# A change to a kernel

A Trainium2 kernel in Tile. Each change is traced through the code before it is run; then its result is given, and at the end why.

## The inputs

From the reference program:

~~~python
kernel_name = 'mk_cond_resid_d2_seqx_r4_6ac99e'
_drawn_inputs = setup_inputs
def setup_inputs(seed: int=0):
    np.random.seed(seed)
    _w = jnp.asarray
    def _rec_inputs():
        import jax
        import jax.numpy as jnp
        _rk = jax.random.key(seed)
        x = -0.000125 + 0.9999 * jax.random.normal(jax.random.fold_in(_rk, 1), (16, 256, 256), jnp.float32)
        _lenS = 256 - jax.random.randint(jax.random.fold_in(_rk, 7), (16,), 0, max(1, 256 // 4) + 1, jnp.int32)
        _lenS2 = 256 - jax.random.randint(jax.random.fold_in(_rk, 8), (16,), 0, max(1, 256 // 4) + 1, jnp.int32)
        cond_1024 = jax.random.uniform(jax.random.fold_in(_rk, 11), (16, 256), jnp.float32, 0.0, 0.999927)
        return (x, cond_1024)
    x, cond_1024 = _rec_inputs()
    def _L0_cond_setup():
        import jax, jax.numpy as jnp
        import numpy as np
        DT = 0.001
        key = jax.random.key(seed)
        k1, k2 = jax.random.split(key)
        inputs = jax.random.normal(k1, (16, 512, 256), dtype=jnp.float32)
        initial_state = jax.random.uniform(k2, (16, 256), dtype=jnp.float32)
        return {'inputs': inputs, 'initial_state': initial_state}
    _L0_cond_all = _L0_cond_setup()
    _L0_cond_in = {k: v for k, v in _L0_cond_all.items() if k in ()}
    del _L0_cond_all
    def _L1_cond_setup():
        import jax, jax.numpy as jnp
        import numpy as np
        D, HS, HE, E, K = (256, 512, 256, 8, 2)
        B, T = (4, 256)
        N_SHARED = 1
        key = jax.random.key(seed)
        ks = jax.random.split(key, 9)
        g = lambda k, shape, s: jax.random.normal(k, shape, jnp.float32) * s
        return {'x': g(ks[0], (B, T, D), 1.0), 't_emb': g(ks[1], (B, D), 1.0), 'router_W': g(ks[2], (2 * D, E), 0.01), 'router_bias': jnp.zeros((E,), jnp.float32), 'w1': g(ks[3], (D, HS), 0.02), 'w3': g(ks[4], (D, HS), 0.02), 'w2': g(ks[5], (HS, D), 0.02), 'W1e': g(ks[6], (E, D, HE), 0.02), 'W2e': g(ks[7], (E, HE, D), 0.02)}
    _L1_cond_all = _L1_cond_setup()
    _L1_cond_in = {k: v for k, v in _L1_cond_all.items() if k in ('router_W', 'router_bias', 'w1', 'w3', 'w2', 'W1e', 'W2e')}
    del _L1_cond_all
    return {'x': x, 'cond_1024': cond_1024, 'L1_cond_router_W': _L1_cond_in['router_W'], 'L1_cond_router_bias': _L1_cond_in['router_bias'], 'L1_cond_w1': _L1_cond_in['w1'], 'L1_cond_w3': _L1_cond_in['w3'], 'L1_cond_w2': _L1_cond_in['w2'], 'L1_cond_W1e': _L1_cond_in['W1e'], 'L1_cond_W2e': _L1_cond_in['W2e']}
def setup_inputs(seed=0):
    import zlib
    import numpy as np
    out = dict(_drawn_inputs(seed))
    spreads = {'L1_cond_router_bias': (0.0, 0.646)}
    factors = {'L1_cond_router_W': 5.024, 'L1_cond_W1e': 4.891, 'L1_cond_W2e': 4.037}
    for name, (base, spread) in spreads.items():
        noise = np.random.default_rng([zlib.crc32(name.encode()), seed]).standard_normal(out[name].shape)
        drawn = base * np.exp(spread * noise) if base else spread * noise
        out[name] = jnp.asarray(drawn.astype(out[name].dtype))
    for name, factor in factors.items():
        out[name] = (out[name] * factor).astype(out[name].dtype)
    return out
~~~

## The kernel

This version passes the check below. Lines that stand in the diff are not repeated here, as marked.

~~~python
from contextlib import ExitStack
import numpy as np
import concourse.bass as bass
import concourse.tile as tile
from concourse import mybir
from concourse.ap import dram_disjoint_views
from concourse.bass import ts
from concourse.masks import make_identity
from concourse._compat import with_exitstack
F32 = mybir.dt.float32
BF16 = mybir.dt.bfloat16
I32 = mybir.dt.int32
AF = mybir.ActivationFunctionType
ALU = mybir.AluOpType
AX = mybir.AxisListType
PSUM = bass.MemoryType.PSUM
DRAM = bass.MemoryType.DRAM
PE = mybir.EngineType.PE
SP = mybir.EngineType.SP
ACT = mybir.EngineType.Activation
DT = 0.001
SPIKE = float(np.float32(1.0) / np.float32(DT))
THIRD = float(np.float32(1.0) / np.float32(3.0))
BIG = 3.0e38
LOWEST = -87.0
P = 128
# ... lines 27 to 33 stand in the diff
    tc: tile.TileContext,
    x: bass.AP,
    cond: bass.AP,
    router_w: bass.AP,
    router_b: bass.AP,
    w1: bass.AP,
    w3: bass.AP,
    w2: bass.AP,
    w1e: bass.AP,
    w2e: bass.AP,
    out: bass.AP,
):
    nc = tc.nc
    B, T, D = x.shape
    HS = w1.shape[1]
    E, _, HE = w1e.shape
    NT = B * T
    KD = D // P
    KH = HE // P
# ... lines 53 to 64 stand in the diff
    tmp = ctx.enter_context(tc.tile_pool(name="tmp", bufs=1))
    rt = ctx.enter_context(tc.tile_pool(name="rt", bufs=2))
# ... lines 67 to 87 stand in the diff
    nc.scalar.dma_start(out=rw_n, in_=router_w.rearrange("(k p) e -> p k e", p=P))
    rb = const.tile([P, E], F32)
    nc.scalar.dma_start(out=rb, in_=router_b.partition_broadcast(P))
    w1_sb = const.tile([P, KD, HS], F32)
# ... lines 92 to 107 stand in the diff
            nc.sync.dma_start(
                out=we_v[:, es, KD + k], in_=w2e[es, ts(k, P), :].rearrange("e p d -> p e d")
# ... lines 110 to 116 stand in the diff
    region = const.tile([P, J, E], F32)
# ... lines 118 to 129 stand in the diff
    nc.gpsimd.memset(before_b, 1.0)
    nc.gpsimd.affine_select(
        out=before_b,
        in_=before_b,
        compare_op=ALU.is_gt,
        fill=0.0,
        base=0,
        pattern=[[1, P]],
        channel_multiplier=-1,
# ... lines 139 to 236 stand in the diff
                nc.tensor.matmul(
                    pl[ts(j, 32), :],
                    lhsT=rw[:, k, :],
                    rhs=x1[:, k, ts(j, P)],
# ... lines 241 to 286 stand in the diff
            nc.tensor.matmul(
                pr[:, d:, :], lhsT=ones_b, rhs=hot[:, : J - d, :], start=False, stop=False
            )
        nc.tensor.matmul(
            pr,
            lhsT=ones_b,
            rhs=counts_b[i % 2][:, None, :].to_broadcast([P, J, E]),
            start=False,
            stop=True,
# ... lines 296 to 394 stand in the diff
    nc.vector.tensor_tensor(ends_i, pcnt, region[:, 0, :], ALU.add)
    FITS = "made on the chip from counts that add up to the number of rows"
    for e in range(E):
        eng, dma = ((SP, nc.sync), (ACT, nc.scalar))[e % 2]
        end = nc.values_load(
            ends_i[0:1, e : e + 1],
            engines=[eng],
            min_val=e * REGION,
# ... lines 403 to 409 stand in the diff
    nblk = const.tile([P, E], F32)
    nc.vector.tensor_copy(nblk, nblk_i)
    ends = const.tile([P, E], F32)
    nc.vector.tensor_tensor_scan(ends, keep[:, 1 : E + 1], nblk, 0.0, ALU.mult, ALU.add)
    past = const.tile([P, E], F32)
    nc.vector.tensor_scalar(past, ends, bidx, None, ALU.is_le)
    which = const.tile([P, 1], F32)
    nc.vector.tensor_reduce(which, past, AX.X, ALU.add)
    nc.vector.tensor_tensor(past, past, nblk, ALU.mult)
    first = const.tile([P, 1], F32)
    nc.vector.tensor_reduce(first, past, AX.X, ALU.add)
    nc.vector.tensor_tensor(first, bidx, first, ALU.subtract)
    nc.vector.tensor_scalar(first, first, float(P), None, ALU.mult)
    table_f = const.tile([P, 2], F32)
# ... lines 424 to 457 stand in the diff
        pt = p_t.tile([P, KD, P], F32, tag="pt", name=f"p{name}")
        for k in range(KD):
            nc.tensor.transpose(pt[:, k, :], src[:, ts(k, P)], ident)
        t = blk.tile([P, KD, P], F32, tag=tag, name=name)
# ... lines 462 to 468 stand in the diff
            engines=[PE],
            min_val=0,
            max_val=(E - 1) * EW,
            skip_runtime_bounds_check_because=FITS,
        )
        block[b]["off"] = off
        xt = block[b].pop("xt")
        ph = p_h.tile([P, HE], F32, tag="ph", name=f"phe_{b}")
        for k in range(KD):
            nc.tensor.matmul(
                ph,
                lhsT=xt[:, k, :],
                rhs=we[:, bass.ds(off + k * HE, HE)],
                start=(k == 0),
                stop=(k == KD - 1),
            )
        hb = blk.tile([P, HE], F32, tag="hb", name=f"hb_{b}")
        nc.scalar.activation(hb, ph, AF.Gelu)
        block[b]["hb"] = hb
    def turn_h(b):
        block[b]["ht"] = turn(block[b].pop("hb"), f"hbt_{b}", "hbt", nc.vector.tensor_copy)
    def down(b):
        off, ht = block[b]["off"], block[b].pop("ht")
        py = p_acc.tile([P, D], F32, tag="acc", name=f"py_{b}")
        for k in range(KH):
            nc.tensor.matmul(
                py,
                lhsT=ht[:, k, :],
                rhs=we[:, bass.ds(off + KD * HE + k * D, D)],
# ... lines 498 to 508 stand in the diff
        if b + AHEAD < NBLK:
            load_block(b + AHEAD)
        if b < NBLK:
            turn_x(b)
        if 0 <= b - 3 < NBLK:
            down(b - 3)
        if 0 <= b - 2 < NBLK:
# ... lines 516 to 558 stand in the diff
    "x",
    "cond_1024",
    "L1_cond_router_W",
    "L1_cond_router_bias",
    "L1_cond_w1",
    "L1_cond_w3",
    "L1_cond_w2",
    "L1_cond_W1e",
    "L1_cond_W2e",
]
def kernel(**inputs):
    import concourse.bacc as _bacc
    import concourse.tile as _tile
    from concourse.bass_utils import run_bass_kernel_spmd as _run
    nc = _bacc.Bacc("TRN2", target_bir_lowering=False, num_devices=1)
    arrays, args = {}, []
    for name in _INS:
        a = np.ascontiguousarray(inputs[name])
        arrays[f"in_{name}_dram"] = a
        args.append(
            nc.dram_tensor(
                f"in_{name}_dram", a.shape, mybir.dt.from_np(a.dtype), kind="ExternalInput"
            ).ap()
        )
    args.append(
        nc.dram_tensor("out_0_dram", inputs["x"].shape, F32, kind="ExternalOutput").ap()
    )
    with _tile.TileContext(nc) as tc:
        kernel_body(tc, *args)
    r = _run(nc, [arrays], core_ids=[0])
    return r.results[0]["out_0_dram"]
~~~

## The check

Each version is built for the chip and then run in the instruction-level simulator with its race detector on. The run must end, and the outputs must be finite and agree with the reference within bounds. A version can fail by a data race, a semaphore race, a deadlock, NaN or inf, wrong values, a read of memory that it has not written, or a refusal by the build. The simulator fills memory that was never written with NaN and refuses most reads of bytes that still belong to an earlier tile. Tile gives a tile its slot at its first write; tiles of one tag take their slots in the order in which the code first writes them, while other ready work may be reordered; a deadlock over slots is found when the kernel is built. The race detector takes semaphore waits and drains, with what follows from them, as order. Queue order serves between TensorE's matmuls and transposes, except in the row-tile case below; on another engine it does not order a compute instruction's write after an earlier compute instruction's read, whatever the distance. It also counts as data races, when nothing orders them, two engines on one PSUM bank and 32-partition quadrant, reads included; two matmuls from different row tiles of one tiling mode into one bank and quadrant; and two Pool instructions in which different Q7 cores both read or both write the same 16 partitions, the cores being counted from each operand's start partition. A wait on an engine's compute instruction covers its earlier compute instructions. Most reads of SBUF or PSUM bytes last written under another tensor's name are refused, padding included.

## Change 1, to the kernel above

~~~diff
--- before.py
+++ after.py
@@ -27,7 +27,6 @@
 N = 512
 SEG = 16
 TOPK = 2
-EARLY = 5
 @with_exitstack
 def kernel_body(
     ctx: ExitStack,
@@ -53,12 +52,14 @@
     KS = HS // P
     NB = N // T
     J = N // P
+    G = KD * NB
     NCHUNK = NT // N
+    NTT = NT // P
     NSEG = T // SEG
     NBLK = NT * TOPK // P + E - 1
     REGION = NT + P
-    SPARE = (E - 1) * P
     EW = KD * HE + KH * D
+    ROW = D + 2
     const = ctx.enter_context(tc.tile_pool(name="const", bufs=1))
     xin = ctx.enter_context(tc.tile_pool(name="xin", bufs=2))
     prep = ctx.enter_context(tc.tile_pool(name="prep", bufs=2))
@@ -67,21 +68,26 @@
     keepp = ctx.enter_context(tc.tile_pool(name="keepp", bufs=NCHUNK))
     hid = ctx.enter_context(tc.tile_pool(name="hid", bufs=2))
     blk = ctx.enter_context(tc.tile_pool(name="blk", bufs=3))
-    gat = ctx.enter_context(tc.tile_pool(name="gat", bufs=12))
+    back = ctx.enter_context(tc.tile_pool(name="back", bufs=2))
     dram = ctx.enter_context(tc.tile_pool(name="dram", bufs=1, space=DRAM))
-    p_h = ctx.enter_context(tc.tile_pool(name="p_h", bufs=4, space=PSUM))
-    p_t = ctx.enter_context(tc.tile_pool(name="p_t", bufs=2, space=PSUM))
+    p_h = ctx.enter_context(tc.tile_pool(name="p_h", bufs=3, space=PSUM))
+    p_t = ctx.enter_context(tc.tile_pool(name="p_t", bufs=3, space=PSUM))
     p_acc = ctx.enter_context(tc.tile_pool(name="p_acc", bufs=2, space=PSUM))
     xf = x.rearrange("b t d -> (b t) d")
     of = out.rearrange("b t d -> (b t) d")
-    xs = dram.tile([E * REGION + SPARE, D], F32, name="xs")
-    ys = dram.tile([NBLK * P, D], F32, name="ys")
-    xs_w = dram_disjoint_views(xs, NT * TOPK // P + E + 1)
-    def load_x(i):
+    xs = dram.tile([E * REGION + P, ROW], F32, name="xs")
+    ys = dram.tile([NT * TOPK, D], F32, name="ys")
+    NPAIR = NT * TOPK // P
+    xs_w = dram_disjoint_views(xs, NPAIR + E + 1)
+    ys_w = dram_disjoint_views(ys, NBLK)
+    def load_x(i, pieces=1):
         xn = xin.tile([P, J, D], F32, tag="xn", name=f"xn_{i}")
-        nc.sync.dma_start(out=xn, in_=xf[ts(i, N), :].rearrange("(j p) d -> p j d", p=P))
+        src = xf[ts(i, N), :].rearrange("(j p) d -> p j d", p=P)
+        for h in range(pieces):
+            js = ts(h, J // pieces)
+            (nc.sync, nc.scalar)[h % 2].dma_start(out=xn[:, js], in_=src[:, js])
         return xn
-    xns = {0: load_x(0)}
+    xns = {0: load_x(0, 2)}
     cond_n = const.tile([B, D], F32)
     nc.scalar.dma_start(out=cond_n, in_=cond)
     rw_n = const.tile([P, 2 * KD, E], F32)
@@ -92,16 +98,15 @@
     w3_sb = const.tile([P, KD, HS], F32)
     w2_sb = const.tile([P, KS, D], F32)
     nc.sync.dma_start(out=w1_sb, in_=w1.rearrange("(k p) h -> p k h", p=P))
-    nc.scalar.dma_start(out=w3_sb, in_=w3.rearrange("(k p) h -> p k h", p=P))
+    nc.sync.dma_start(out=w3_sb, in_=w3.rearrange("(k p) h -> p k h", p=P))
+    xns[1] = load_x(1)
     nc.sync.dma_start(out=w2_sb, in_=w2.rearrange("(s p) d -> p s d", p=P))
-    xns[1] = load_x(1)
     we = const.tile([P, E * EW], F32)
     we_v = we.rearrange("p (e k h) -> p e k h", e=E, h=HE)
-    half = E // 2
-    for g in range(2):
-        es = ts(g, half)
+    def load_experts(g):
+        es = ts(g, 2)
         for k in range(KD):
-            nc.scalar.dma_start(
+            nc.sync.dma_start(
                 out=we_v[:, es, k], in_=w1e[es, ts(k, P), :].rearrange("e p h -> p e h")
             )
         for k in range(KH):
@@ -110,7 +115,7 @@
             )
     ident = const.tile([P, P], F32)
     make_identity(nc, ident)
-    keep = const.tile([P, KD * NB * T], F32)
+    keep = const.tile([P, KD * N], F32)
     nc.gpsimd.memset(keep, 1.0)
     nc.gpsimd.memset(keep.rearrange("p (s q) -> p s q", q=SEG)[:, :, 0:1], 0.0)
     order = const.tile([P, J, E], F32)
@@ -118,12 +123,6 @@
     for e in range(E):
         nc.gpsimd.memset(order[:, :, e : e + 1], float(E - e))
         nc.gpsimd.memset(region[:, :, e : e + 1], float(e * REGION))
-    zero = const.tile([P, D], F32)
-    nc.gpsimd.memset(zero, 0.0)
-    nc.sync.dma_start(
-        out=xs_w[NT * TOPK // P + E][E * REGION :, :].rearrange("(s p) d -> p s d", p=P),
-        in_=zero[:, None, :].to_broadcast([P, E - 1, D]),
-    )
     ones_b = const.tile([P, P], BF16)
     nc.gpsimd.memset(ones_b, 1.0)
     before_b = const.tile([P, P], BF16)
@@ -139,98 +138,150 @@
     )
     bidx_i = const.tile([P, 1], I32)
     nc.gpsimd.iota(bidx_i, pattern=[[0, 1]], base=0, channel_multiplier=1)
+    twice_i = const.tile([P, NTT + 1], I32)
+    nc.gpsimd.iota(twice_i[:, :NTT], pattern=[[2 * P, NTT]], base=0, channel_multiplier=2)
+    nc.gpsimd.iota(twice_i[:, NTT:], pattern=[[0, 1]], base=NT * TOPK, channel_multiplier=0)
+    zero = const.tile([P, ROW], F32)
+    nc.gpsimd.memset(zero, 0.0)
+    nc.gpsimd.tensor_copy(zero[:, D : D + 1], twice_i[:, NTT:])
+    nc.gpsimd.dma_start(out=xs_w[NPAIR + E][E * REGION :, :], in_=zero)
     bidx = const.tile([P, 1], F32)
-    nc.vector.tensor_copy(bidx, bidx_i)
     rw = const.tile([P, 2 * KD, 32], F32)
     nc.vector.memset(rw, 0.0)
-    nc.vector.tensor_copy(rw[:, :, :E], rw_n)
-    cond_t = const.tile([P, KD, B], F32)
-    for k in range(KD):
-        pc = p_t.tile([P, B], F32, tag="pt", name=f"pc_{k}")
-        nc.tensor.transpose(pc, cond_n[:, ts(k, P)], ident[:B, :B])
-        nc.vector.tensor_copy(cond_t[:, k, :], pc)
-    cond_v = cond_t.rearrange("p k (i b) -> p k i b", b=NB)
-    rc = const.tile([P, NCHUNK], F32)
-    prc = p_t.tile([P, NCHUNK], F32, tag="pt", name="prc")
-    for j in range(J):
-        for k in range(KD):
-            nc.tensor.matmul(
-                prc[ts(j, 32), :],
-                lhsT=rw[:, KD + k, :],
-                rhs=cond_v[:, k, :, j * P // T],
-                start=(k == 0),
-                stop=(k == KD - 1),
-            )
-    nc.vector.tensor_copy(rc, prc)
-    counts = const.tile([P, E], F32)
-    nc.vector.memset(counts, 0.0)
     counts_b = [const.tile([P, E], BF16, name=f"counts_b{i}") for i in range(2)]
     nc.vector.memset(counts_b[0], 0.0)
-    NTT = NT // P
     chosen = [const.tile([P, NTT, E], F32, name=f"chosen{q}") for q in range(TOPK)]
-    row_f = [const.tile([P, NTT], F32, name=f"row_f{q}") for q in range(TOPK)]
-    x1s, x1ts, gates = {}, {}, {}
-    shared_done = set()
-    def prepare(i):
+    sig = const.tile([P, NTT, E], F32)
+    x1s, x1ts = {}, {}
+    for i in range(NCHUNK):
+        x1ts[i] = keepp.tile([P, J, ROW], F32, tag="x1t", name=f"x1t_{i}")
+        nc.gpsimd.tensor_copy(x1ts[i][:, :, D], twice_i[:, ts(i, J)])
+    cond_t = const.tile([P, KD, B], F32)
+    rc = const.tile([P, NCHUNK], F32)
+    def turn_cond():
+        for k in range(KD):
+            pc = p_t.tile([P, B], F32, tag="pt", name=f"pc_{k}")
+            nc.tensor.transpose(pc, cond_n[:, ts(k, P)], ident[:B, :B])
+            nc.vector.tensor_copy(cond_t[:, k, :], pc)
+    def cond_logits():
+        nc.vector.tensor_copy(rw[:, :, :E], rw_n)
+        cond_v = cond_t.rearrange("p k (i b) -> p k i b", b=NB)
+        prc = p_t.tile([P, NCHUNK], F32, tag="pt", name="prc")
+        for j in range(J):
+            for k in range(KD):
+                nc.tensor.matmul(
+                    prc[ts(j, 32), :],
+                    lhsT=rw[:, KD + k, :],
+                    rhs=cond_v[:, k, :, j * P // T],
+                    start=(k == 0),
+                    stop=(k == KD - 1),
+                )
+        nc.vector.tensor_copy(rc, prc)
+    def elementwise(i, parts):
         xn = xns.pop(i)
         xt = prep.tile([P, KD, N], F32, tag="xt", name=f"xt_{i}")
-        rates = tmp.tile([P, KD * N], F32, tag="ta", name=f"rates_{i}")
+        rates = tmp.tile([P, KD, N], F32, tag="rates", name=f"rates_{i}")
         for k in range(KD):
             pt = p_t.tile([P, N], F32, tag="pt", name=f"pt_{i}_{k}")
             for j in range(J):
                 nc.tensor.transpose(pt[:, ts(j, P)], xn[:, j, ts(k, P)], ident)
+            nc.scalar.activation(rates[:, k, :], pt, AF.Relu, scale=DT)
             nc.scalar.copy(xt[:, k, :], pt)
         if i + 2 < NCHUNK:
             xns[i + 2] = load_x(i + 2)
-        xt2 = xt.rearrange("p k n -> p (k n)")
-        G = KD * NB
-        nc.vector.tensor_scalar(rates, xt2, 0.0, DT, ALU.max, ALU.mult)
-        yield
-        seg = tmp.tile([P, KD * N], F32, tag="tb", name=f"seg_{i}")
-        nc.vector.tensor_tensor_scan(seg, keep, rates, 0.0, ALU.mult, ALU.add)
-        seg_v = seg.rearrange("p (g s q) -> p g s q", g=G, q=SEG)
-        tot = tmp.tile([P, G, NSEG], F32, tag="tot", name=f"tot_{i}")
-        nc.vector.memset(tot[:, :, 0:1], 0.0)
-        nc.vector.tensor_copy(tot[:, :, 1:NSEG], seg_v[:, :, : NSEG - 1, SEG - 1])
-        base = tmp.tile([P, G * NSEG], F32, tag="base", name=f"base_{i}")
-        nc.vector.tensor_tensor_scan(
-            base, keep[:, : G * NSEG], tot.rearrange("p g s -> p (g s)"), 0.0, ALU.mult, ALU.add
-        )
-        cs = tmp.tile([P, KD * N], F32, tag="ta", name=f"cs_{i}")
-        nc.vector.tensor_tensor(
-            cs.rearrange("p (s q) -> p s q", q=SEG),
-            seg.rearrange("p (s q) -> p s q", q=SEG),
-            base[:, :, None].to_broadcast([P, G * NSEG, SEG]),
-            ALU.add,
-        )
+        yield
+        groups = [range(a, a + parts) for a in range(0, KD, parts)]
+        def cut(t, ks):
+            return t[:, ks[0] : ks[-1] + 1]
+        seg = tmp.tile([P, KD, N], F32, tag="tb", name=f"seg_{i}")
+        tot = tmp.tile([P, KD, NB, NSEG], F32, tag="tot", name=f"tot_{i}")
+        base = tmp.tile([P, KD, NB * NSEG], F32, tag="base", name=f"base_{i}")
+        cs = tmp.tile([P, KD, N], F32, tag="ta", name=f"cs_{i}")
+        nc.vector.memset(tot[:, :, :, 0:1], 0.0)
+        for ks in groups:
+            n = len(ks) * N
+            nc.vector.tensor_tensor_scan(
+                cut(seg, ks).rearrange("p k n -> p (k n)"),
+                keep[:, :n],
+                cut(rates, ks).rearrange("p k n -> p (k n)"),
+                0.0,
+                ALU.mult,
+                ALU.add,
+            )
+            if ks is groups[0]:
+                yield
+            g = len(ks) * NB
+            nc.vector.tensor_copy(
+                cut(tot, ks).rearrange("p k b s -> p (k b) s")[:, :, 1:],
+                cut(seg, ks).rearrange("p k (b s q) -> p (k b) s q", b=NB, q=SEG)[
+                    :, :, : NSEG - 1, SEG - 1
+                ],
+            )
+            nc.vector.tensor_tensor_scan(
+                cut(base, ks).rearrange("p k s -> p (k s)"),
+                keep[:, : g * NSEG],
+                cut(tot, ks).rearrange("p k b s -> p (k b s)"),
+                0.0,
+                ALU.mult,
+                ALU.add,
+            )
+            nc.vector.tensor_tensor(
+                cut(cs, ks).rearrange("p k (s q) -> p (k s) q", q=SEG),
+                cut(seg, ks).rearrange("p k (s q) -> p (k s) q", q=SEG),
+                cut(base, ks)
+                .rearrange("p k s -> p (k s)")[:, :, None]
+                .to_broadcast([P, g * NSEG, SEG]),
+                ALU.add,
+            )
         yield
         c = tmp.tile([P, KD, NB, T + 1], F32, tag="tb", name=f"c_{i}")
+        ri = tmp.tile([P, KD, NB, T + 1], I32, tag="tc", name=f"ri_{i}")
         cb = cond_t[:, :, ts(i, NB)]
         nc.vector.tensor_copy(c[:, :, :, 0], cb)
-        nc.vector.tensor_tensor(
-            c[:, :, :, 1:],
-            cs.rearrange("p (k b t) -> p k b t", k=KD, b=NB),
-            cb[:, :, :, None].to_broadcast([P, KD, NB, T]),
-            ALU.add,
-        )
-        cf = c.rearrange("p k b t -> p (k b t)")
-        ri = tmp.tile([P, G * (T + 1)], I32, tag="tc", name=f"ri_{i}")
-        nc.vector.tensor_copy(ri, cf)
-        up = tmp.tile([P, G * (T + 1)], F32, tag="ta", name=f"up_{i}")
-        nc.vector.tensor_tensor(up, ri, cf, ALU.is_gt)
-        yield
-        fl = tmp.tile([P, G, T + 1], F32, tag="tb", name=f"fl_{i}")
-        nc.vector.tensor_tensor(fl.rearrange("p g t -> p (g t)"), ri, up, ALU.subtract)
-        sp = tmp.tile([P, KD * N], F32, tag="ta", name=f"sp_{i}")
-        nc.vector.tensor_tensor(
-            sp.rearrange("p (g t) -> p g t", g=G), fl[:, :, 1:], fl[:, :, :T], ALU.subtract
-        )
-        x1 = keepp.tile([P, KD, N], F32, tag="x1", name=f"x1_{i}", bufs=5)
-        nc.vector.scalar_tensor_tensor(
-            x1.rearrange("p k n -> p (k n)"), sp, SPIKE, xt2, ALU.mult, ALU.add
-        )
+        for ks in groups:
+            for k in ks:
+                for b in range(NB):
+                    nc.scalar.activation(
+                        c[:, k, b, 1:], cs[:, k, ts(b, T)], AF.Identity, bias=cb[:, k, b : b + 1]
+                    )
+            nc.scalar.copy(cut(ri, ks), cut(c, ks))
+        yield
+        up = tmp.tile([P, KD, NB, T + 1], F32, tag="ta", name=f"up_{i}")
+        fl = tmp.tile([P, KD, NB, T + 1], F32, tag="tb", name=f"fl_{i}")
+        sp = tmp.tile([P, KD, N], F32, tag="ta", name=f"sp_{i}")
+        x1 = keepp.tile([P, KD, N], F32, tag="x1", name=f"x1_{i}", bufs=6)
+        def flat(t, ks):
+            return cut(t, ks).rearrange("p k b t -> p (k b t)")
+        for ks in groups:
+            nc.vector.tensor_tensor(flat(up, ks), flat(ri, ks), flat(c, ks), ALU.is_gt)
+            nc.vector.tensor_tensor(flat(fl, ks), flat(ri, ks), flat(up, ks), ALU.subtract)
+            if ks is groups[0]:
+                yield
+            f = cut(fl, ks).rearrange("p k b t -> p (k b) t")
+            nc.vector.tensor_tensor(
+                cut(sp, ks).rearrange("p k (b t) -> p (k b) t", b=NB),
+                f[:, :, 1:],
+                f[:, :, :T],
+                ALU.subtract,
+            )
+            if ks is groups[0]:
+                yield
+            nc.vector.scalar_tensor_tensor(
+                cut(x1, ks).rearrange("p k n -> p (k n)"),
+                cut(sp, ks).rearrange("p k n -> p (k n)"),
+                SPIKE,
+                cut(xt, ks).rearrange("p k n -> p (k n)"),
+                ALU.mult,
+                ALU.add,
+            )
         x1s[i] = x1
         yield
+    def route(i):
+        x1, x1t = x1s[i], x1ts[i]
+        def small(tag, shape=(P, J, E), dt=F32):
+            return rt.tile(list(shape), dt, tag=tag, name=f"{tag}_{i}")
+        def wide(a):
+            return a[:, :, None].to_broadcast([P, J, E])
         pl = p_t.tile([P, P], F32, tag="pt", name=f"pl_{i}")
         for k in range(KD):
             for j in range(J):
@@ -241,46 +292,37 @@
                     start=(k == 0),
                     stop=(k == KD - 1),
                 )
-        lt = rt.tile([P, P], F32, tag="lt", name=f"lt_{i}")
+        yield
+        lt = small("lt", (P, P))
         nc.vector.tensor_scalar(lt, pl, rc[:, i : i + 1], LOWEST, ALU.add, ALU.max)
-        x1t = keepp.tile([P, J, D], F32, tag="x1t", name=f"x1t_{i}")
-        for h in range(J // 2):
-            px = p_t.tile([P, 2, D], F32, tag="pt", name=f"px_{i}_{h}")
-            for q in range(2):
-                for k in range(KD):
-                    nc.tensor.transpose(px[:, q, ts(k, P)], x1[:, k, ts(2 * h + q, P)], ident)
-            nc.scalar.copy(x1t[:, ts(h, 2), :], px)
-        x1ts[i] = x1t
+        yield
         pn = p_t.tile([P, J, 32], F32, tag="pt", name=f"pn_{i}")
         nc.tensor.transpose(pn.rearrange("p j e -> p (j e)"), lt, ident)
-        yield
-        def small(tag, shape=(P, J, E), dt=F32):
-            return rt.tile(list(shape), dt, tag=tag, name=f"{tag}_{i}")
-        def wide(a):
-            return a[:, :, None].to_broadcast([P, J, E])
-        s = small("s")
-        nc.scalar.activation(s, pn[:, :, :E], AF.Exp, scale=-1.0)
-        nc.vector.tensor_scalar(s, s, 1.0, None, ALU.add)
-        nc.vector.reciprocal(s, s)
+        s = sig[:, ts(i, J), :]
+        ex = small("ex")
+        nc.scalar.activation(ex, pn[:, :, :E], AF.Exp, scale=-1.0)
+        yield
+        nc.vector.tensor_scalar(ex, ex, 1.0, None, ALU.add)
+        nc.vector.reciprocal(s, ex)
         sel = small("sel")
         nc.vector.tensor_tensor(sel, s, rb[:, None, :].to_broadcast([P, J, E]), ALU.add)
-        def first_best(sc, tag):
-            best = small(f"best{tag}", (P, J))
+        def first_best(sc, q, key_at):
+            best = small(f"best{q}", (P, J))
             nc.vector.tensor_reduce(best, sc, AX.X, ALU.max)
-            key = small(f"key{tag}")
+            key = small(f"key{q}")
             nc.vector.tensor_tensor(key, sc, wide(best), ALU.is_equal)
             nc.vector.tensor_tensor(key, key, order, ALU.mult)
-            nc.vector.tensor_reduce(best, key, AX.X, ALU.max)
-            hot = chosen[tag][:, ts(i, J), :]
-            nc.vector.tensor_tensor(hot, key, wide(best), ALU.is_equal)
+            nc.vector.tensor_reduce(key_at, key, AX.X, ALU.max)
+            hot = chosen[q][:, ts(i, J), :]
+            nc.vector.tensor_tensor(hot, key, wide(key_at), ALU.is_equal)
             return hot
-        hots = [first_best(sel, 0)]
+        hots = [first_best(sel, 0, x1t[:, :, D + 1])]
         sel2 = small("sel2")
         nc.vector.scalar_tensor_tensor(sel2, hots[0], -BIG, sel, ALU.mult, ALU.add)
-        yield
-        hots.append(first_best(sel2, 1))
+        hots.append(first_best(sel2, 1, small("second", (P, J))))
         hot = small("hot", dt=BF16)
         nc.vector.tensor_tensor(hot, hots[0], hots[1], ALU.add)
+        yield
         pr = p_t.tile([P, J, E], F32, tag="pt", name=f"pr_{i}")
         nc.tensor.matmul(pr, lhsT=before_b, rhs=hot, start=True, stop=False)
         for d in range(1, J):
@@ -296,99 +338,124 @@
         )
         seen = small("seen", (P, E))
         nc.vector.tensor_reduce(seen, hot.rearrange("p j e -> p e j"), AX.X, ALU.add)
-        nc.vector.tensor_tensor(counts, counts, seen, ALU.add)
-        nc.vector.tensor_copy(counts_b[(i + 1) % 2], counts)
+        nc.vector.tensor_tensor(counts_b[(i + 1) % 2], counts_b[i % 2], seen, ALU.add)
+        yield
+        for h in range(J // 2):
+            px = p_t.tile([P, 2, D], F32, tag="pt", name=f"px_{i}_{h}")
+            for q in range(2):
+                for k in range(KD):
+                    nc.tensor.transpose(px[:, q, ts(k, P)], x1[:, k, ts(2 * h + q, P)], ident)
+            nc.scalar.copy(x1t[:, ts(h, 2), :D], px)
+        yield
         row = small("row")
         nc.vector.tensor_tensor(row, pr, region, ALU.add)
-        ri2 = small("rowi", (P, TOPK * J), I32)
+        mine = small("mine", (P, TOPK, J, E))
+        at = small("at", (P, TOPK, J))
         for q in range(TOPK):
-            mine = small(f"mine{q}")
-            nc.vector.tensor_tensor(mine, row, hots[q], ALU.mult)
-            nc.vector.tensor_reduce(row_f[q][:, ts(i, J)], mine, AX.X, ALU.add)
-            nc.vector.tensor_copy(ri2[:, ts(q, J)], row_f[q][:, ts(i, J)])
+            nc.vector.tensor_tensor(mine[:, q], row, hots[q], ALU.mult)
+        nc.vector.tensor_reduce(at, mine, AX.X, ALU.add)
+        at_i = small("at_i", (P, TOPK, J), I32)
+        nc.vector.tensor_copy(at_i, at)
+        yield
         for j in range(J):
             for q in range(TOPK):
                 nc.gpsimd.indirect_dma_start(
                     out=xs_w[(i * J + j) * TOPK + q][:, :],
-                    out_offset=bass.IndirectOffsetOnAxis(
-                        ap=ri2[:, q * J + j : q * J + j + 1], axis=0
-                    ),
+                    out_offset=bass.IndirectOffsetOnAxis(ap=at_i[:, q, j : j + 1], axis=0),
                     in_=x1t[:, j, :],
                     in_offset=None,
                 )
         yield
-        gq = keepp.tile([P, TOPK, J], F32, tag="gq", name=f"gq_{i}")
-        for q in range(TOPK):
-            pick = small(f"pick{q}")
-            nc.vector.tensor_tensor(pick, s, hots[q], ALU.mult)
-            nc.vector.tensor_reduce(gq[:, q, :], pick, AX.X, ALU.add)
-        den = small("den", (P, J))
-        nc.vector.tensor_tensor(den, gq[:, 0, :], gq[:, 1, :], ALU.add)
-        ok = small("ok", (P, J))
-        nc.vector.tensor_scalar(ok, den, 1e-9, None, ALU.is_gt)
-        nc.vector.tensor_scalar(den, den, 1e-9, None, ALU.add)
-        nc.vector.reciprocal(den, den)
-        nc.vector.tensor_tensor(den, den, ok, ALU.mult)
-        nc.vector.tensor_scalar(ok, ok, -0.5, 0.5, ALU.mult, ALU.add)
-        for q in range(TOPK):
-            nc.vector.tensor_tensor(gq[:, q, :], gq[:, q, :], den, ALU.mult)
-            nc.vector.tensor_tensor(gq[:, q, :], gq[:, q, :], ok, ALU.add)
-        nc.vector.tensor_scalar(gq, gq, THIRD, None, ALU.mult)
-        gates[i] = gq
-        yield
-    def shared_hidden(i, u, ht):
+    def shared_units(i):
+        ht = hid.tile([P, KS, N], F32, tag="ht", name=f"hs_{i}")
         x1 = x1s[i]
-        ps = []
-        for w in (w1_sb, w3_sb):
-            ph = p_h.tile([P, N], F32, tag="ph", name=f"ph_{i}_{u}_{len(ps)}")
-            for k in range(KD):
-                nc.tensor.matmul(
-                    ph, lhsT=w[:, k, ts(u, P)], rhs=x1[:, k, :], start=(k == 0), stop=(k == KD - 1)
-                )
-            ps.append(ph)
-        act = hid.tile([P, N], F32, tag="act", name=f"as_{i}_{u}")
-        nc.scalar.activation(act, ps[0], AF.Silu)
-        nc.vector.tensor_tensor(ht[:, u, :], act, ps[1], ALU.mult)
-    def shared_out(i, ht, h):
-        pa = p_acc.tile([P, 2, D], F32, tag="acc", name=f"pa_{i}_{h}")
-        for q in range(2):
-            for s in range(KS):
-                nc.tensor.matmul(
-                    pa[:, q, :],
-                    lhsT=ht[:, s, ts(2 * h + q, P)],
-                    rhs=w2_sb[:, s, :],
-                    start=(s == 0),
-                    stop=(s == KS - 1),
-                )
-        bs = x1ts[i][:, ts(h, 2), :]
-        nc.vector.scalar_tensor_tensor(bs, pa, THIRD, bs, ALU.mult, ALU.add)
-    def shared(i, between):
-        ht = hid.tile([P, KS, N], F32, tag="ht", name=f"hs_{i}")
         for u in range(KS):
-            shared_hidden(i, u, ht)
-            between()
-            between()
+            ps = []
+            for w in (w1_sb, w3_sb):
+                ph = p_h.tile([P, N], F32, tag="ph", name=f"ph_{i}_{u}_{len(ps)}")
+                for k in range(KD):
+                    nc.tensor.matmul(
+                        ph,
+                        lhsT=w[:, k, ts(u, P)],
+                        rhs=x1[:, k, :],
+                        start=(k == 0),
+                        stop=(k == KD - 1),
+                    )
+                ps.append(ph)
+            act = hid.tile([P, N], F32, tag="act", name=f"as_{i}_{u}")
+            nc.scalar.activation(act, ps[0], AF.Silu)
+            nc.vector.tensor_tensor(ht[:, u, :], act, ps[1], ALU.mult)
+            yield
         for h in range(J // 2):
-            shared_out(i, ht, h)
-            if h == J // 2 - 1:
-                shared_done.add(i)
-            between()
-    pending = []
-    for i in range(NCHUNK):
-        pending.append(prepare(i))
-    def advance():
-        while pending:
-            try:
-                next(pending[0])
-                return
-            except StopIteration:
-                pending.pop(0)
-    while 0 not in x1s:
-        advance()
-    for i in range(EARLY):
-        shared(i, advance)
-    while pending:
-        advance()
+            pa = p_acc.tile([P, 2, D], F32, tag="acc", name=f"pa_{i}_{h}")
+            for q in range(2):
+                for s in range(KS):
+                    nc.tensor.matmul(
+                        pa[:, q, :],
+                        lhsT=ht[:, s, ts(2 * h + q, P)],
+                        rhs=w2_sb[:, s, :],
+                        start=(s == 0),
+                        stop=(s == KS - 1),
+                    )
+            bs = x1ts[i][:, ts(h, 2), :D]
+            nc.vector.scalar_tensor_tensor(bs, pa, THIRD, bs, ALU.mult, ALU.add)
+            parts_done(i, h)
+            yield
+    done = {(i, h): 0 for i in range(NCHUNK) for h in range(J // 2)}
+    def parts_done(i, h):
+        done[i, h] += 1
+        if i == NCHUNK - 1:
+            halves = [h] if done[i, h] == 2 else []
+        else:
+            halves = range(J // 2) if all(done[i, g] == 2 for g in range(J // 2)) else []
+        if halves:
+            js = slice(2 * halves[0], 2 * halves[-1] + 2)
+            nc.sync.dma_start(
+                out=of[ts(i, N), :].rearrange("(j p) d -> p j d", p=P)[:, js],
+                in_=x1ts[i][:, js, :D],
+            )
+    def all_shared():
+        for i in range(NCHUNK):
+            yield from shared_units(i)
+    shared = all_shared()
+    def unit(n=1):
+        for _ in range(n):
+            next(shared, None)
+    el = elementwise(0, 1)
+    turn_cond()
+    next(el)
+    cond_logits()
+    for _ in el:
+        pass
+    el = elementwise(1, KD)
+    next(el)
+    for i in range(1, NCHUNK + 1):
+        ro = route(i - 1)
+        if i > NCHUNK - 1:
+            el = iter(())
+        nxt = elementwise(i + 1, KD) if i + 1 < NCHUNK else iter(())
+        next(ro)
+        next(el, None)
+        unit()
+        next(ro)
+        next(el, None)
+        next(ro)
+        next(el, None)
+        next(ro)
+        unit()
+        next(ro)
+        next(el, None)
+        next(ro)
+        next(nxt, None)
+        unit(1 + (i % 2))
+        next(ro)
+        next(el, None)
+        next(ro)
+        next(el, None)
+        if 1 <= i <= E // 2:
+            load_experts(i - 1)
+        el = nxt
+    nc.vector.tensor_copy(bidx, bidx_i)
     pcnt = p_t.tile([P, E], F32, tag="pt", name="pcnt")
     nc.tensor.matmul(pcnt, lhsT=ones_b, rhs=counts_b[NCHUNK % 2], start=True, stop=True)
     ends_i = const.tile([P, E], I32)
@@ -403,7 +470,7 @@
             max_val=e * REGION + NT,
             skip_runtime_bounds_check_because=FITS,
         )
-        dma.dma_start(out=xs_w[NT * TOPK // P + e][bass.ds(end, P), :], in_=zero)
+        dma.dma_start(out=xs_w[NPAIR + e][bass.ds(end, P), :], in_=zero)
     nblk_i = const.tile([P, E], I32)
     nc.vector.tensor_scalar(nblk_i, pcnt, float(P - 1), None, ALU.add)
     nc.vector.tensor_scalar(nblk_i, nblk_i, 7, None, ALU.arith_shift_right)
@@ -424,34 +491,28 @@
     nc.vector.scalar_tensor_tensor(
         table_f[:, 0:1], which, float(REGION), first, ALU.mult, ALU.add
     )
+    nc.vector.tensor_scalar(table_f[:, 0:1], table_f[:, 0:1], float(E * REGION), None, ALU.min)
     nc.vector.tensor_scalar(table_f[:, 1:2], which, float(E - 1), float(EW), ALU.min, ALU.mult)
     table = const.tile([P, 2], I32)
     nc.vector.tensor_copy(table, table_f)
-    move = const.tile([P, E], F32)
-    nc.vector.tensor_tensor(move, ends, nblk, ALU.subtract)
-    nc.vector.scalar_tensor_tensor(move, move, float(P), region[:, 0, :], ALU.mult, ALU.subtract)
-    rows = []
-    for q in range(TOPK):
-        by = const.tile([P, NTT, E], F32, name=f"by{q}")
-        nc.vector.tensor_tensor(
-            by, chosen[q], move[:, None, :].to_broadcast([P, NTT, E]), ALU.mult
-        )
-        at = const.tile([P, NTT], F32, name=f"at{q}")
-        nc.vector.tensor_reduce(at, by, AX.X, ALU.add)
-        nc.vector.tensor_tensor(at, at, row_f[q], ALU.add)
-        at_i = const.tile([P, NTT], I32, name=f"at_i{q}")
-        nc.vector.tensor_copy(at_i, at)
-        rows.append(at_i)
+    diag = const.tile([P, P], BF16)
+    nc.vector.tensor_scalar(which, which, -1.0, float(E), ALU.mult, ALU.add)
+    nc.vector.tensor_scalar(diag, ident, which, None, ALU.mult)
+    pcode = p_t.tile([P, NBLK], F32, tag="pt", name="pcode")
+    nc.tensor.matmul(pcode, lhsT=ones_b, rhs=diag[:, :NBLK], start=True, stop=True)
+    code = const.tile([P, NBLK], F32)
+    nc.vector.tensor_copy(code, pcode)
+    unit(1)
     block = {}
     def load_block(b):
         row = nc.values_load(
             table[b : b + 1, 0:1],
             engines=[SP],
             min_val=0,
-            max_val=E * REGION + SPARE - P,
+            max_val=E * REGION,
             skip_runtime_bounds_check_because=FITS,
         )
-        xb = blk.tile([P, D], F32, tag="xb", name=f"xb_{b}", bufs=6)
+        xb = blk.tile([P, ROW], F32, tag="xb", name=f"xb_{b}", bufs=6)
         nc.sync.dma_start(out=xb, in_=xs[bass.ds(row, P), :])
         block[b] = {"xb": xb}
     def turn(src, name, tag, copy):
@@ -462,7 +523,13 @@
         copy(t, pt)
         return t
     def turn_x(b):
-        block[b]["xt"] = turn(block[b].pop("xb"), f"xbt_{b}", "xbt", nc.vector.tensor_copy)
+        xb = block[b].pop("xb")
+        block[b]["xt"] = turn(xb, f"xbt_{b}", "xbt", nc.vector.tensor_copy)
+        to = blk.tile([P, 1], I32, tag="to", name=f"to_{b}", bufs=8)
+        nc.vector.scalar_tensor_tensor(
+            to, xb[:, D + 1 :], code[:, b : b + 1], xb[:, D : D + 1], ALU.is_equal, ALU.add
+        )
+        block[b]["to"] = to
     def up(b):
         off = nc.values_load(
             table[b : b + 1, 1:2],
@@ -498,11 +565,39 @@
                 start=(k == 0),
                 stop=(k == KH - 1),
             )
-        yb = blk.tile([P, D], F32, tag="yb", name=f"yb_{b}")
+        yb = blk.tile([P, D], F32, tag="yb", name=f"yb_{b}", bufs=4)
         nc.scalar.copy(yb, py)
-        nc.sync.dma_start(out=ys[ts(b, P), :], in_=yb)
+        nc.gpsimd.indirect_dma_start(
+            out=ys_w[b][:, :],
+            out_offset=bass.IndirectOffsetOnAxis(ap=block[b]["to"][:, 0:1], axis=0),
+            in_=yb,
+            in_offset=None,
+            bounds_check=NT * TOPK - 1,
+            oob_is_err=False,
+        )
         del block[b]
-    AHEAD = 4
+    gates = const.tile([P, TOPK, NTT], F32)
+    def make_gates():
+        for q in range(TOPK):
+            nc.vector.tensor_tensor(chosen[q], sig, chosen[q], ALU.mult)
+            nc.vector.tensor_reduce(gates[:, q, :], chosen[q], AX.X, ALU.add)
+            yield
+        den = const.tile([P, NTT], F32, name="den")
+        nc.vector.tensor_tensor(den, gates[:, 0, :], gates[:, 1, :], ALU.add)
+        ok = const.tile([P, NTT], F32, name="ok")
+        nc.vector.tensor_scalar(ok, den, 1e-9, None, ALU.is_gt)
+        nc.vector.tensor_scalar(den, den, 1e-9, None, ALU.add)
+        nc.vector.reciprocal(den, den)
+        nc.vector.tensor_tensor(den, den, ok, ALU.mult)
+        nc.vector.tensor_scalar(ok, ok, -0.5, 0.5, ALU.mult, ALU.add)
+        yield
+        for q in range(TOPK):
+            nc.vector.tensor_tensor(gates[:, q, :], gates[:, q, :], den, ALU.mult)
+            nc.vector.tensor_tensor(gates[:, q, :], gates[:, q, :], ok, ALU.add)
+        nc.vector.tensor_scalar(gates, gates, THIRD, None, ALU.mult)
+        yield
+    AHEAD = 5
+    gating = make_gates()
     for b in range(AHEAD):
         load_block(b)
     for b in range(NBLK + 3):
@@ -516,43 +611,34 @@
             turn_h(b - 2)
         if 0 <= b - 1 < NBLK:
             up(b - 1)
-    got = {}
-    def fetch(t):
-        for q in range(TOPK):
-            yg = gat.tile([P, D], F32, tag="yg", name=f"yg_{t}_{q}")
-            nc.gpsimd.indirect_dma_start(
-                out=yg,
-                out_offset=None,
-                in_=ys[:, :],
-                in_offset=bass.IndirectOffsetOnAxis(
-                    ap=rows[q][:, t : t + 1], axis=0
-                ),
-            )
-            got[t, q] = yg
-    def add(t):
-        i, j = divmod(t, J)
-        bs = x1ts[i][:, j, :]
-        for q in range(TOPK):
-            nc.vector.scalar_tensor_tensor(
-                bs, got.pop((t, q)), gates[i][:, q, j : j + 1], bs, ALU.mult, ALU.add
-            )
-        if j == J - 1:
-            assert i in shared_done
-            nc.sync.dma_start(
-                out=of[ts(i, N), :].rearrange("(j p) d -> p j d", p=P), in_=x1ts[i]
-            )
+        if b >= 8:
+            next(gating, None)
     def combine():
-        for t in range(NT // P):
-            fetch(t)
-            if t >= 4:
-                add(t - 4)
+        for i in range(NCHUNK):
+            yc = back.tile([P, J, TOPK, D], F32, tag="yc", name=f"yc_{i}")
+            (nc.sync, nc.scalar)[i % 2].dma_start(
+                out=yc,
+                in_=ys[ts(i, N * TOPK), :].rearrange("(j p q) d -> p j q d", p=P, q=TOPK),
+            )
             yield
-        for t in range(NT // P - 4, NT // P):
-            add(t)
-        yield
+            for h in range(J // 2):
+                for j in range(2 * h, 2 * h + 2):
+                    bs = x1ts[i][:, j, :D]
+                    for q in range(TOPK):
+                        nc.vector.scalar_tensor_tensor(
+                            bs,
+                            yc[:, j, TOPK - 1 - q, :],
+                            gates[:, q, i * J + j : i * J + j + 1],
+                            bs,
+                            ALU.mult,
+                            ALU.add,
+                        )
+                parts_done(i, h)
+                yield
     comb = combine()
-    for i in range(EARLY, NCHUNK):
-        shared(i, lambda: next(comb, None))
+    for _ in shared:
+        next(comb, None)
+        next(comb, None)
     for _ in comb:
         pass
 _INS = [
~~~

### Trace

1. Inventory, in diff order.
   - Constants: EARLY and SPARE go; G, NTT and ROW = 258 appear.
   - Pools: `gat` is replaced by `back` (2). PSUM `p_h` goes 4→3 and `p_t` 2→3, `p_acc` stays 2.
   - DRAM: `xs` becomes [33920, 258], `ys` [8192, 256], with 73 and 71 disjoint views.
   - Loads: `load_x` gains pieces, and expert weights load in four pairs.
   - `keep`, `zero` and `twice_i` change or appear. `x1t` gets columns D and D+1.
   - `elementwise` and `route` replace `prepare`; several ops move to ScalarE.
   - `counts_b` accumulates in bf16. A new driver interleaves the generators.
   - Table clamp, `diag`/`code`, `to`, the scatter into `ys` and batch gates are new, and `combine` is rewritten.

2. Sizes: NT=4096, N=512, NCHUNK=8, J=4, NB=2, NTT=32, NPAIR=64, NBLK=71, REGION=4224, EW=1024. The highest `xs_w` index is NPAIR+E=72 of 73 views. PSUM is 3+3+2=8 banks, and each tile is at most 2 KiB, so it exactly fits.

3. SBUF bytes per partition, rounding to 32.
   - const: `we` 32768, w1/w3/w2 12288, `keep` 4096, `chosen` 2048, `sig` 1024, `zero` 1056, `cond_n` 1024, the rest about 3.7K; together 58048.
   - `xin` 8192, `prep` 8192; `tmp` 4096+3×4128+512=16992; `rt` 2×1792=3584.
   - `keepp` 8×4128+6×4096=57600; `hid` 20480.
   - `blk` 6336+3×3072+4096+256=19904; `back` 16384.
   - The sum is 209376 against about 208 KiB. It fits by about 3,400 bytes, if no unseen tile is large.

4. Elementwise yields: after transposes, after the first scan, after `cs`, after `ri`, after `fl` of group 0, after `sp` of group 0, after `x1s[i]`: seven. The driver gives one as `nxt`, then six as `el` (after route steps 1, 2, 3, 5, 7, 8). So `x1s[i]` exists when `route(i)` starts. At i=8 `el` is empty. Route has eight yields and eight `next(ro)` calls, so the scatters are emitted.

5. Are slots with bufs=1 cyclic in `elementwise(0, 1)`, which has two groups? `fl` (tag "tb") is first written for group 0 before `up` of group 1 reads `c`, also "tb". So `fl` waits for the release of `c`, which needs `up` group 1. That instruction reads only `ri` and `c` and writes the already placed `up`; it does not need `fl`. It is ready work and can be scheduled first.
   `sp` (tag "ta") likewise waits for `fl` group 1, which reads `ri` and `up` and needs no `sp`. Both graphs are acyclic. For chunks 1 to 7 there is one group, and `up` precedes `fl` in plain order. `rates` has its own tag and is rewritten only after the prior chunk's scan.

6. "pt" with 3 slots: `pr` of chunk i-1 stays live across two `px` tiles and two of chunk i+1's `pt` tiles. Its reader `row` needs `pr`, `region` and nothing from those tiles, so no cycle forms.

7. "x1" with 6 slots: shared units come 4, 3, 4, 3... per loop, 28 in all, then `unit(1)`. `x1_6` is written in loop 6 and needs `x1_0` free; its last shared reader is unit 4, in loop 1. `x1_7` needs units through 10, emitted by loop 3.

8. Does shared output modify `x1t` before the scatter copies it? Chunk 0's outputs are units 5 and 6, in loop 2, and its scatters are in loop 1. Chunk 1's first is unit 11 in loop 3, after scatters in loop 2. The gap only grows, so the scatters read first in code order and Tile orders the later write.

9. Numerics. `AF.Relu, scale=DT` gives the same product as max then multiply. `AF.Identity` with `bias=cb` is one rounded add; the Trainium skill says scale and bias apply as one fused multiply-add with a single rounding. `ri` on ScalarE may round differently from truncation, but `ri - (ri > c)` is floor either way. `base` resets at 16 values, one (k, b) group, since NSEG=16. bf16 counts stay at most 32 per partition, exact.

10. Row payload: `twice_i` is 256·col + 2p = 2·token, and column D+1 is written by `tensor_reduce(key_at, ...)` with E−e. All 258 columns are written before the scatter: the `px` copies, the Pool copy, the reduce. `code` is ones × diag(E−which), integers up to 8, exact in bf16. `to` is 2·token + 1 for first choice, else 2·token. `combine` uses slot `TOPK - 1 - q`, so q=0 reads slot 1. Matches.

11. Padding rows: `zero[:, D]` = 8192 and key 0. In real blocks `to`=8192; in surplus blocks `which`=8, `code`=0, so `to`=8193. Both exceed `bounds_check=NT * TOPK - 1` = 8191 and are dropped with `oob_is_err=False`. Surplus blocks read row min(…, 33792), the 128 zero rows written through `xs_w[72]`. Partial blocks are covered by the P rows written at `end`.

12. Is every `ys` row written, and once? Each token picks two distinct experts through `sel2`, giving slots 0 and 1, with no duplicates. The 71 scatters touch disjoint rows, and `combine` reads `ys` itself afterwards, so the view claim is true. Row (j p q) is i·1024+j·256+2p+q, the scatter's index.

13. Block tags: "xb" holds b..b+5, six slots. "to" lives from `turn_x(b)` to `down(b)`, four trips of eight. `which` is overwritten only after both `table_f` columns. Matmul `diag[:, :NBLK]` is bf16 with bf16 `ones_b`. One-PSUM-input holds for `pa`, `ps[1]`, `pr` and `pl`.

14. Gates: `next(gating)` from b=8 runs 66 times against four yields, so THIRD is applied before `combine`. `combine` has 24 yields and 19 shared units give up to 38 nexts. `parts_done` reaches 2 for every half; chunks 0–6 store once both halves complete, chunk 7 stores per half, each after its final in-place add.

15. Weighing: the riskiest new access is the `ys` scatter with padding rows, closed by `bounds_check=NT * TOPK - 1` against 8192 and 8193. The tightest structure is the one-slot reuse in chunk 0, closed by `up` and `fl` of group 1 being independent of the waiting write. Space is close but adds up. The forecast is that the version should pass.

Verdict before the run: it passes the check (chance of passing: 77 in 100).

### Result

The version passed the check.

## Why change 1 passed

A near version failed with a data race:

~~~text
RaceCondition: Single-core race (core 0)
WRITE(ys_94) without proper synchronization with prior op WRITE(ys_94) that updates DMASW2_49 to 208, but this WRITE only waited on DMASW2_49 >= 192. Both are SDMA packets (numbered per (queue, engine) ring, over the whole run, in the order their producers registered them): prior is packet #98 on SWDGE queue 0 (qPoolDynamic) engine 0; current is packet #99 on SWDGE queue 0 (qPoolDynamic) engine 1: different SDMA engines of one queue, and nothing but a waited semaphore orders packets across engines. Remedy: wait the earlier DMA's semaphore before issuing the later one, or keep every packet of o [cut]
[cut]
~~~

From that version to this one:

~~~diff
--- before.py
+++ after.py
@@ -77,5 +77,5 @@
     of = out.rearrange("b t d -> (b t) d")
     xs = dram.tile([E * REGION + P, ROW], F32, name="xs")
-    ys = dram.tile([NT * TOPK + P, D], F32, name="ys")
+    ys = dram.tile([NT * TOPK, D], F32, name="ys")
     NPAIR = NT * TOPK // P
     xs_w = dram_disjoint_views(xs, NPAIR + E + 1)
@@ -141,5 +141,5 @@
     twice_i = const.tile([P, NTT + 1], I32)
     nc.gpsimd.iota(twice_i[:, :NTT], pattern=[[2 * P, NTT]], base=0, channel_multiplier=2)
-    nc.gpsimd.iota(twice_i[:, NTT:], pattern=[[0, 1]], base=NT * TOPK, channel_multiplier=1)
+    nc.gpsimd.iota(twice_i[:, NTT:], pattern=[[0, 1]], base=NT * TOPK, channel_multiplier=0)
     zero = const.tile([P, ROW], F32)
     nc.gpsimd.memset(zero, 0.0)
@@ -573,4 +573,6 @@
             in_=yb,
             in_offset=None,
+            bounds_check=NT * TOPK - 1,
+            oob_is_err=False,
         )
         del block[b]
~~~

The easiest place to break is the expert scatter into `ys`. `ys_w = dram_disjoint_views(ys, NBLK)` declares the 71 scatters disjoint, so Tile puts no wait between them for their writes to `ys`, yet padding rows of many blocks carry filler indices.

Here every filler index starts from `base=NT * TOPK` with `channel_multiplier=0`, giving 8192. `to` is then 8192 in partly filled blocks and 8193 in surplus ones. Both exceed `bounds_check=NT * TOPK - 1`, which is 8191, and `oob_is_err=False` drops them. Real rows go to 2·token or 2·token + 1 once each, so the disjointness claim is true.

The near version had `NT * TOPK + P` rows, filler 8192 + p and no `bounds_check` argument. Padding of different blocks could then land on the same spare rows. Its message reports two `WRITE(ys_94)` on SWDGE queue 0, engines 0 and 1, where the later waited for 192 and not 208. It does not name the blocks, but real rows are unique across the scatters and the printed diff changes only the filler rows and their bounds, so the overlap is between padding rows of two scatters.

The deciding rule is in the message and in the Trainium skill's DMA page: one queue does not order DMAs across engines; a wait on the earlier one's completion semaphore does. What the chip does with dropped indices is not run.

The trace in hindsight. The forecast was right. Step 12 decided it with step 11: filler 8192 and 8193 lie above 8191, so the 71 scatters write distinct rows. Recounted: 209376 bytes, seven yields of `elementwise`, eight of `route`, 28 units in the loops and 19 left, 66 `next(gating)` calls for four yields. Step 3 allowed for unseen tiles, and step 5 rested on independent ready work being scheduled ahead of a waiting write. The pass settles both for this build: space sufficed and no slot deadlock was found.

To carry over. Where scatters go through `dram_disjoint_views`, work out the index of every padding and surplus row as well as the real ones, and check that each is either unique across the views or beyond a `bounds_check` that drops it.
